# A change to a kernel

A Trainium2 kernel in raw Bass. Each change is traced through the code before it is run; then its result is given, and at the end why.

## The inputs

The reference program's inputs, by name, type and shape:

~~~text
L0_attn_x: float32 [32, 256, 128]
L0_attn_Wq: float32 [128, 128]
L0_attn_bq: float32 [128]
L0_attn_Wk: float32 [128, 128]
L0_attn_bk: float32 [128]
L0_attn_Wv: float32 [128, 128]
L0_attn_bv: float32 [128]
L0_attn_Wo: float32 [128, 128]
L0_attn_bo: float32 [128]
L0_ffn_w1_w: float32 [512, 128]
L0_ffn_w1_s: float32 [512]
L0_ffn_w2_w: float32 [512, 128]
L0_ffn_w2_s: float32 [512]
L0_ffn_h1_w: float32 [512, 512]
L0_ffn_h1_s: float32 [512]
L0_ffn_h2_w: float32 [512, 512]
L0_ffn_h2_s: float32 [512]
L0_ffn_w3_w: float32 [128, 512]
L0_ffn_w3_s: float32 [128]
~~~

## The kernel

This version passes the check below. Parts that the changes do not touch are left out, as marked.

~~~python
from contextlib import ExitStack
import numpy as np
import concourse.bass as bass
from concourse import mybir
F32 = mybir.dt.float32
F32R = mybir.dt.float32r
BF16 = mybir.dt.bfloat16
I32 = mybir.dt.int32
ALU = mybir.AluOpType
ACT = mybir.ActivationFunctionType
AX_X = mybir.AxisListType.X
P = 128
B, T, D = 32, 256, 128
H, HD = 16, 8
FF = 512
KT = FF // P
PAIRS = B // 2
TOK = 2 * T
TT = TOK // P
U, C = 4, 4
BIG = -(2.0 ** 100)
EPS = 1e-5
ROW_DATA, ROW_MAX, ROWS = 4, 28, 30
Q_PARTS, K_PARTS = "hlh", "hhl"
AFTER_S = {
    0: [("gu", 0), ("pv", 1, 3)], 1: [("gu", 1), ("araw", 1), ("ghi", 0)], 2: [("gu", 2), ("atr", 1), ("anorm", 1), ("ghi", 1)],
    3: [("gu", 3), ("ghi", 2)], 4: [("atT", 1), ("ghi", 3), ("table", "gelu")],
    5: [("wo",), ("h", 1, 0)], 6: [("h", 1, 1), ("qx",)], 7: [("h", 1, 2), ("qq",)],
    8: [("h", 1, 3)], 9: [("mT", 0), ("qhi",), ("qstack",)], 10: [("h", 2, 0), ("zt", 1), ("lnstat", 1), ("rstd", 1)],
    11: [("h", 2, 1)], 12: [("lnnorm", 1), ("h", 2, 2)], 13: [("h", 2, 3)], 14: [("qk",), ("table", "exp")],
}
AFTER_ST = {
    0: [("w3",)], 1: [("mT", 1), ("res2",)], 2: [("khi",), ("kstack",), ("qv",)], 4: [("zt", 2), ("lnstat", 2)], 5: [("rstd", 2)],
    6: [("x1t",)], 7: [("lnnorm", 2)], 8: [("xload",), ("x1split",)], 11: [("araw", 0)], 13: [("atr", 0), ("anorm", 0)],
    15: [("atT", 0), ("table", "silu")],
}
HP = H // 2
def make_schedule():
    steps = []
    for n in range(2 * HP):
        steps.append(("s", n // HP, n % HP))
        if n % HP == HP - 1:
            steps.append(("max", n // HP))
        steps += AFTER_S.get(n, [])
    for n in range(2 * HP):
        steps.append(("st", n // HP, n % HP))
        steps.append(("sel", n // HP, n % HP))
        if n % 2 == 1:
            g = n // 2 - 2
            if g >= 0:
# ... lines 51 to 55 left out
SCHEDULE = make_schedule()
STAGE_L = [("pv", 1, 3), ("araw", 1), ("atr", 1), ("anorm", 1), ("atT", 1),
           ("wo",), ("zt", 1), ("lnstat", 1), ("rstd", 1), ("lnnorm", 1), ("x1t",), ("x1split",)]
PAIR_OF_STAGE = {"Q": 1, "A": 0, "L": -1, "F": -2, "X": 2, "T": 0}
def stage_of(s):
    if s in STAGE_L:
        return "L"
    if s[0] in ("qx", "qq", "qhi", "qstack", "qk", "khi", "kstack", "qv"):
        return "Q"
    if s[0] in ("gu", "ghi", "h", "w3", "res2", "zt", "lnstat", "rstd", "lnnorm"):
        return "F"
    return {"xload": "X", "table": "T"}.get(s[0], "A")
F_UNITS = [(n, m) for m in range(KT) for n in ("g", "u")] + [
    ("h", i, m) for i in (1, 2) for m in range(KT)] + [("w3",), ("zt", 2)]
F_BY_ACT = [u for u in F_UNITS if u[0] in "gh"]
ONE_KINDS = ("qx", "qq", "qk", "qv", "mT", "atr", "atT", "wo", "zt", "x1t")
TABLES = [s for s in SCHEDULE if s[0] == "table"]
ONE_UNITS = [s for s in SCHEDULE if s[0] in ONE_KINDS and s != ("zt", 2)]
def build_layer(nc, x, wq, wk, wv, wo, vecs, bv, w1, w2, h1, h2, w3, qrows, krows, out):
    ctx = ExitStack()
    with ctx:
        def sb(name, shape, dt=F32):
            return ctx.enter_context(nc.sbuf_tensor(name, shape, dt))
        def sem(name):
            return ctx.enter_context(nc.semaphore(name))
        class Signal:
            def __init__(self, name, per, unit=1):
                self.sem, self.per, self.unit = sem(name), per, unit
            def wait(self, eng, pair, k=None):
                v = (pair * self.per + (self.per if k is None else k)) * self.unit
                if isinstance(v, int) and v <= 0:
                    return
                eng.wait_ge(self.sem, v)
        wq_sb, wk_sb = sb("wq_sb", [P, D]), sb("wk_sb", [P, D])
        wv_sb, wo_sb = sb("wv_sb", [P, D]), sb("wo_sb", [P, D])
        vec_sb = sb("vec_sb", [P, 4 + 4 * KT])
        bq_scaled = sb("bq_scaled", [P, 1])
        bv_sb = sb("bv_sb", [P, D])
        ident = sb("ident", [P, P])
        ident_bf = sb("ident_bf", [P, P], BF16)
        mask2 = sb("mask2", [P, 2, P], BF16)
        neg_half = sb("neg_half", [P, TT])
        ones_col = sb("ones_col", [P, 1])
        SPLIT = (("w1", FF), ("w2", FF), ("h1", KT * FF), ("h2", KT * FF), ("w3", KT * D))
        w_hi = {n: sb(n + "_hi", [P, c], F32R) for n, c in SPLIT}
        w_lo = {n: sb(n + "_lo", [P, c], F32R) for n, c in SPLIT}
        lo_max = sb("lo_max", [P, sum(c for _, c in SPLIT) // FF])
        lo_all = sb("lo_all", [P, 1])
        lo_flag = sb("lo_flag", [1, 1])
        table_in, table_out = sb("table_in", [1, 1]), sb("table_out", [1, 1])
        x_tok = sb("x_tok", [P, TT, D])
        xT = [sb(f"xT{i}", [P, TOK]) for i in range(2)]
        qk32 = [sb("q32", [P, TOK]), sb("k32", [P, TOK])]
        qk_hi = [sb("q_hi", [P, TOK], F32R), sb("k_hi", [P, TOK], F32R)]
        qk_lo = [sb("q_lo", [P, TOK], F32R), sb("k_lo", [P, TOK], F32R)]
        qs = [sb(f"qs{i}", [P, U, TOK], F32R) for i in range(2)]
        ks = [sb(f"ks{i}", [P, U, TOK], F32R) for i in range(2)]
        vst = [sb(f"vst{i}", [P, TT, U, C, 32]) for i in range(2)]
        mx3 = sb("mx3", [P, C, U, 3])
        m32 = sb("m32", [P, 2, C, U])
        mhl = sb("mhl", [P, 2, C, 2, U])
        mT_sb = sb("mT_sb", [32, T], F32R)
        pt = [sb(f"pt{i}", [P, C, 3 * P]) for i in range(U)]
        raw = sb("raw", [P, TOK])
        rT = sb("rT", [P, 4, P])
        rec = sb("rec", [P, 4, C, 2])
        attn = sb("attn", [P, 2, D])
        attT = sb("attT", [P, TOK])
        zT = [sb(f"zT{i}", [P, TOK]) for i in (1, 2)]
        st6 = [sb(f"st6_{i}", [P, TT, 6]) for i in (1, 2)]
        mv = [sb(f"mv{i}", [P, TT, 2]) for i in (1, 2)]
        ve = [sb(f"ve{i}", [P, TT]) for i in (1, 2)]
        rstd = [sb(f"rstd{i}", [P, TT]) for i in (1, 2)]
        x1 = sb("x1", [P, TT, D])
        x1T = [sb(f"x1T{i}", [P, TOK]) for i in range(2)]
        x1hi, x1lo = sb("x1hi", [P, TOK], F32R), sb("x1lo", [P, TOK], F32R)
        sg = sb("sg", [P, 2, TOK])
        hf = sb("hf", [P, 4, TOK])
        h_hi = [sb(f"hhi{i}", [P, KT, TOK], F32R) for i in range(2)]
        h_lo = [sb(f"hlo{i}", [P, KT, TOK], F32R) for i in range(2)]
        o_tok = sb("o_tok", [P, TT, D])
        ps = ctx.enter_context(nc.psum_tensor("ps", [P, 8, TOK], F32))
        SCORE, FB, PVB, ONE = ((0, 1), (2, 3)), (4, 5), 6, 7
        LN_BANK = (ONE, FB[1])
        proj_in = sem("proj_in")
        rows_in = sem("rows_in")
        ffn_in = sem("ffn_in")
        bq_ready = sem("bq_ready")
        pool_const, vst_zero = sem("pool_const"), sem("vst_zero")
        rows_done = sem("rows_done")
        split_hi, split_lo, split_mx = sem("split_hi"), sem("split_lo"), sem("split_mx")
        lo_summed, lo_product, flag_ready = sem("lo_summed"), sem("lo_product"), sem("flag_ready")
        x_loaded = Signal("x_loaded", 1, 16)
        q_full = Signal("q_full", 4)
        xT_ready = Signal("xT_ready", 1)
        qk32_ready = Signal("qk32_ready", 2)
        qkhi_ready = Signal("qkhi_ready", 2)
        qklo_ready = Signal("qklo_ready", 2)
        v_ready = Signal("v_ready", 2)
        stacked = Signal("stacked", 24, 16)
        s_full = Signal("s_full", 2 * HP)
        s_free = Signal("s_free", 2 * HP)
        m_step = Signal("m_step", 8)
        mT_full = Signal("mT_full", 2)
        mT_ready = Signal("mT_ready", 2)
        m_sent = Signal("m_sent", 8, 16)
        t_full = Signal("t_full", 2 * HP)
        t_free = Signal("t_free", 2 * HP)
        masked = Signal("masked", 2 * HP)
        pv_done = Signal("pv_done", 8)
        raw_ready = Signal("raw_ready", 2)
        at_full = Signal("at_full", 4)
        rT_ready = Signal("rT_ready", 2)
        rec_ready = Signal("rec_ready", 2)
        attn_ready = Signal("attn_ready", 8)
        attT_ready = Signal("attT_ready", 2)
        l_full = Signal("l_full", 3)
        e_full = Signal("e_full", 2)
        f_full = Signal("f_full", 4 * KT)
        f_act = Signal("f_act", len(F_BY_ACT))
        f_dve = Signal("f_dve", KT)
        zT_ready = [Signal(f"zT{i}_ready", 1) for i in (1, 2)]
        ln_stats = [Signal(f"ln{i}_stats", TT) for i in (1, 2)]
        ln_mv = [Signal(f"ln{i}_mv", TT) for i in (1, 2)]
        ln_ve = [Signal(f"ln{i}_ve", 1) for i in (1, 2)]
        ln_rstd = [Signal(f"ln{i}_rstd", 1) for i in (1, 2)]
        ln_part = [Signal(f"ln{i}_part", TT) for i in (1, 2)]
        x1T_ready = Signal("x1T_ready", 1)
        x1hi_ready = Signal("x1hi_ready", 1)
        x1lo_ready = Signal("x1lo_ready", 1)
        h0hi_ready = Signal("h0hi_ready", KT)
# ... lines 187 to 195 left out
        def wait_one(eng, s, t, stages, before):
            uses = [(v, t - 1) for v in ONE_UNITS if stage_of(v) in before]
            uses += [(v, t) for v in ONE_UNITS[:ONE_UNITS.index(s)] if stage_of(v) in stages]
            if uses:
                v, of = uses[-1]
                signal, k = one_read[v]
                signal.wait(eng, of + PAIR_OF_STAGE[stage_of(v)], k)
        def wait_score_banks(eng, n, pair):
            if n < 2:
                t_free.wait(eng, pair - 1, n - 2 + 2 * HP + 1)
            elif n < 2 * HP + 2:
                s_free.wait(eng, pair, n - 1)
            else:
                t_free.wait(eng, pair, n - 2 * HP - 1)
# ... lines 210 to 222 left out
        def first_slot(slot):
            slot(-1, 1, "QX", "")
        def later_slots(eng, slot):
            full = "ALQFX"
            slot(0, 0, "AQX", "QX")
            slot(1, 1, "ALQX", "AQX")
            slot(2, 0, full, "ALQX")
            slot(3, 1, full, full)
            with eng.Fori(0, (PAIRS - 6) // 2) as i:
                slot(2 * i + 4, 0, full, full)
                slot(2 * i + 5, 1, full, full)
            slot(PAIRS - 2, 0, "ALQF", full)
            slot(PAIRS - 1, 1, "ALF", "ALQF")
            slot(PAIRS, 0, "LF", "ALF")
            slot(PAIRS + 1, 1, "F", "LF")
        def steps(t, par, stages):
            for s in SCHEDULE:
                stage = stage_of(s)
                if stage in stages or stage == "T":
                    d = PAIR_OF_STAGE[stage]
                    yield s, t + d, (par + d) % 2
        spare = [hf[:, m, :] for m in range(4)] + [b[:] for b in (x1T[0], zT[0], zT[1], attT, raw)] + [
            b[:].rearrange("p j d -> p (j d)") for b in (x1, o_tok)]
        pieces = [(name, slice(c, c + FF)) for name, cols in SPLIT for c in range(0, cols, FF)]
        staged = [(name, cols, buf) for (name, cols), buf in zip(pieces, spare)]
        assert len(pieces) == len(spare)
        steps_passed = {n: sem("passed_" + n) for n in ("sp", "dve", "pool")}
        def carry(eng, name):
            eng.sem_inc(steps_passed[name], 1)
        block = ctx.enter_context(nc.Block())
        @block.sync
        def _(sp):
            def load_x(q):
                sp.dma_start(x_tok[:], x[q]).then_inc(x_loaded.sem, 16)
            load_x(0)
            for dst, src in ((wq_sb, wq), (vec_sb, vecs), (wk_sb, wk), (wv_sb, wv)):
                sp.dma_start(dst[:], src).then_inc(proj_in, 16)
            sp.dma_start(bv_sb[:], bv.broadcast_to([P, D])).then_inc(proj_in, 16)
            for i, src in enumerate((qrows, krows)):
                sp.dma_start(sg[:, i, :], src).then_inc(rows_in, 16)
            sp.dma_start(wo_sb[:], wo).then_inc(ffn_in, 16)
            src = {"w1": w1, "w2": w2, "h1": h1, "h2": h2, "w3": w3}
            for name, cols, buf in staged:
                sp.dma_start(buf, src[name][:, cols]).then_inc(ffn_in, 16)
            sp.wait_ge(rows_done, ROWS_DONE)
            def slot(t, par, stages, before):
                for s, q, p in steps(t, par, stages):
                    kind = s[0]
                    if kind == "xload":
                        q_full.wait(sp, q - 1, 1)
                        carry(sp, "sp")
                        load_x(q)
                    elif kind in ("qstack", "kstack"):
                        w = ("qstack", "kstack").index(kind)
                        stack = (qs, ks)[w][p]
                        t_full.wait(sp, q - 2)
                        carry(sp, "sp")
                        qklo_ready.wait(sp, q, w + 1)
                        carry(sp, "sp")
                        for part, letter in enumerate((Q_PARTS, K_PARTS)[w]):
                            src = (qk_hi if letter == "h" else qk_lo)[w]
                            for c in range(C):
                                r = 32 * c + ROW_DATA + HD * part
                                sp.dma_start(stack[r:r + HD, :, :].bitcast(F32),
                                             src[32 * c:32 * c + 32, :].bitcast(F32)
                                             ).then_inc(stacked.sem, 16)
                    elif kind == "mT":
                        b = s[1]
                        mT_ready.wait(sp, q, b + 1)
                        carry(sp, "sp")
                        for c in range(C):
                            r = 32 * c + ROW_MAX
                            sp.dma_start(qs[p][r:r + 2, :, b * T:(b + 1) * T].bitcast(F32),
                                         mT_sb[8 * c:8 * c + 8, :].bitcast(F32)).then_inc(m_sent.sem, 16)
                    elif kind == "lnnorm" and s[1] == 2:
                        ln_part[1].wait(sp, q)
                        carry(sp, "sp")
                        sp.dma_start(out[q], o_tok[:]).then_inc(stored.sem, 16)
            first_slot(slot)
            later_slots(sp, slot)
            stored.wait(sp, PAIRS - 1)
        @block.tensor
        def _(pe):
            def slot_program(split_weights):
                def ff_group(acc, name, col, hi, lo, wait_hi, wait_lo):
                    n = len(col)
                    for k in range(n):
                        wait_hi(k)
                        pe.matmul(acc, w_hi[name][:, col[k]:col[k] + P], hi(k), start=(k == 0), stop=False)
                        if split_weights:
                            pe.matmul(acc, w_lo[name][:, col[k]:col[k] + P], hi(k),
                                      start=False, stop=False)
                    for k in range(n):
                        wait_lo(k)
                        last = pe.matmul(acc, w_hi[name][:, col[k]:col[k] + P], lo(k),
                                         start=False, stop=(k == n - 1))
                    return last
                def slot(t, par, stages, before):
                    for s, q, p in steps(t, par, stages):
# ... lines 322 to 324 left out
                        if kind == "qx":
                            x_loaded.wait(pe, q)
                            for j in range(TT):
                                last = pe.transpose(ps[:, ONE, j * P:(j + 1) * P], x_tok[:, j, :], ident[:])
                            last.then_inc(q_full.sem, 1)
                        elif kind in ("qq", "qk"):
                            w = ("qq", "qk").index(kind)
                            xT_ready.wait(pe, q)
                            pe.matmul(ps[:, ONE, :], (wq_sb, wk_sb)[w][:], xT[p][:],
                                      start=True, stop=True).then_inc(q_full.sem, 1)
                        elif kind == "qv":
                            for j in range(TT):
                                last = pe.matmul(ps[:, ONE, j * P:(j + 1) * P], xT[p][:, j * P:(j + 1) * P],
                                                 wv_sb[:], start=True, stop=True)
                            last.then_inc(q_full.sem, 1)
                        elif kind == "s":
                            _, b, n = s
                            u, banks = n // 2, SCORE[n % 2]
                            if (b, n) == (0, 0):
                                stacked.wait(pe, q)
                            wait_score_banks(pe, HP * b + n, q)
                            heads = []
                            for e, bank in enumerate(banks):
                                c = 2 * (n % 2) + e
                                rows = slice(32 * c, 32 * c + ROW_MAX)
                                heads.append((bank, qs[p][rows, u, b * T:(b + 1) * T],
                                              ks[p][rows, u, b * T:(b + 1) * T]))
                            for bank, qr, kr in heads:
                                pe.matmul(ps[:, bank, 0:T], qr[:, P:T], kr, start=True, stop=False,
                                          skip_group_check=True)
                            for bank, qr, kr in heads:
                                pe.matmul(ps[:, bank, T:T + P], qr[:, 0:P], kr[:, 0:P], start=False,
                                          stop=False, skip_group_check=True)
                            for bank, qr, kr in heads:
                                last = pe.matmul(ps[:, bank, P:T + P], ident_bf[:],
                                                 mask2[:].rearrange("p a k -> p (a k)"),
                                                 start=False, stop=True, skip_group_check=True)
                            last.then_inc(s_full.sem, 1)
                        elif kind == "mT":
                            b = s[1]
                            m_step.wait(pe, q, 4 * b + 4)
                            for it in range(2):
                                last = pe.transpose(ps[0:32, ONE, it * P:(it + 1) * P],
                                                    mhl[:, it].rearrange("p c a u -> p (c a u)"), ident[:])
                            last.then_inc(mT_full.sem, 1)
                        elif kind == "st":
                            _, b, n = s
                            u, banks = n // 2, SCORE[n % 2]
                            if n == 0:
                                m_sent.wait(pe, q, 4 * b + 4)
                            wait_score_banks(pe, 2 * HP + HP * b + n, q)
                            for e, bank in enumerate(banks):
                                c = 2 * (n % 2) + e
                                qr = qs[p][32 * c:32 * c + ROWS, u, b * T:(b + 1) * T]
                                kr = ks[p][32 * c:32 * c + ROWS, u, b * T:(b + 1) * T]
                                pe.matmul(ps[:, bank, 0:P], kr[:, P:T], qr[:, P:T], start=True, stop=False,
                                          skip_group_check=True)
                                last = pe.matmul(ps[:, bank, P:P + T], kr[:, 0:P], qr, start=False,
                                                 stop=True, skip_group_check=True)
                            last.then_inc(t_full.sem, 1)
                        elif kind == "pv":
                            _, b, u = s
                            half, odd = u // 2, u % 2
                            masked.wait(pe, q, HP * b + 2 * u + 2)
                            if u == 0:
                                if b == 0:
                                    v_ready.wait(pe, q)
                                raw_ready.wait(pe, q, b)
                            o = half * T
                            for kb in (0, 1):
                                for c in range(C):
                                    acc = ps[32 * c:32 * c + 32, PVB, o + P * kb:o + T]
                                    pr = pt[u][:, c, P:P + T] if kb == 0 else pt[u][:, c, 0:P]
                                    last = pe.matmul(acc, vst[p][:, 2 * b + kb, u, c, :], pr,
                                                     start=(kb == 0 and not odd), stop=(kb == 1 and odd == 1),
                                                     skip_group_check=True)
                            last.then_inc(pv_done.sem, 1)
                        elif kind == "atr":
                            raw_ready.wait(pe, q, s[1] + 1)
                            for j in range(4):
                                last = pe.transpose(ps[:, ONE, j * P:(j + 1) * P], raw[:, j * P:(j + 1) * P],
                                                    ident[:])
                            last.then_inc(at_full.sem, 1)
                        elif kind == "atT":
                            attn_ready.wait(pe, q, 4 * s[1] + 4)
                            for j in range(2):
                                last = pe.transpose(ps[:, ONE, j * P:(j + 1) * P], attn[:, j, :], ident[:])
                            last.then_inc(at_full.sem, 1)
                        elif kind == "wo":
                            attT_ready.wait(pe, q)
                            pe.matmul(ps[:, ONE, :], wo_sb[:], attT[:], start=True, stop=True
                                      ).then_inc(l_full.sem, 1)
                        elif kind == "zt":
# ... lines 418 to 421 left out
                            for j in range(TT):
                                last = pe.transpose(ps[:, LN_BANK[n], j * P:(j + 1) * P],
                                                    zT[n][:, j * P:(j + 1) * P], ident[:])
                            last.then_inc((l_full, e_full)[n].sem, 1)
                        elif kind == "x1t":
                            ln_part[0].wait(pe, q)
                            for j in range(TT):
                                last = pe.transpose(ps[:, ONE, j * P:(j + 1) * P], x1[:, j, :], ident[:])
                            last.then_inc(l_full.sem, 1)
                        elif kind == "gu":
# ... lines 432 to 442 left out
                            def wait_hi(k):
                                if m == 0 and layer == 1:
                                    h0hi_ready.wait(pe, q, k + 1)
                                elif m == 0:
                                    hhi_ready.wait(pe, q, k + 1)
                            def wait_lo(k):
                                if m == 0:
                                    hlo_ready.wait(pe, q, KT * (layer - 1) + k + 1)
# ... lines 451 to 461 left out
                return slot
            pe.wait_ge(pool_const, POOL_CONSTS)
            pe.wait_ge(proj_in, 16 * PROJ_LOADS)
            first_slot(slot_program(split_weights=False))
            pe.wait_ge(lo_summed, 1)
            v_ready.wait(pe, 0)
            pe.matmul(ps[0:1, ONE, 0:1], lo_all[:], ones_col[:], start=True, stop=True).then_inc(lo_product, 1)
            pe.wait_ge(flag_ready, 1)
            flag = pe.value_load(lo_flag[0:1, 0:1].bitcast(I32))
            with pe.If(flag == 0):
                later_slots(pe, slot_program(split_weights=False))
            with pe.Else():
                later_slots(pe, slot_program(split_weights=True))
        @block.scalar
        def _(act):
            act.wait_ge(proj_in, 16 * PROJ_LOADS)
            nc.scalar.mul(bq_scaled[:], vec_sb[:, 0:1], float(HD) ** -0.5).then_inc(bq_ready, 1)
            act.wait_ge(bq_ready, 1)
            act.wait_ge(pool_const, POOL_CONSTS)
            def slot(t, par, stages, before):
                for s, q, p in steps(t, par, stages):
# ... lines 483 to 495 left out
                    elif kind == "st":
                        _, b, n = s
                        u, c = n // 2, 2 * (n % 2)
                        first, last = SCORE[n % 2]
                        t_full.wait(act, q, HP * b + n + 1)
                        if c == 0:
                            pv_done.wait(act, q, U * (b - 1) + u + 1)
                        nc.scalar.activation(pt[u][:, c:c + 2, :], ps[:, first:last + 1, 0:3 * P],
                                             ACT.Exp).then_inc(t_free.sem, 1)
                    elif s == ("araw", 1):
# ... lines 506 to 557 left out
            act.wait_ge(ffn_in, 16 * (1 + len(staged)))
            for name, cols, buf in staged:
                nc.scalar.copy(w_hi[name][:, cols], buf).then_inc(split_hi, 1)
            later_slots(act, slot)
        @block.vector
        def _(dve):
            dve.wait_ge(rows_in, 32)
            for i in range(2):
                for w, stack in enumerate((qs[i], ks[i])):
                    for u in range(U):
                        nc.vector.tensor_copy(stack[:, u, :], sg[:, w, :]).then_inc(rows_done, 1)
            dve.wait_ge(vst_zero, 2)
            for i in range(2):
                for odd in range(2):
                    for j in range(TT):
                        nc.vector.memset(vst[i][:, j, odd::2, :, 16 * odd + HD:16 * odd + HD + 1],
                                         1.0).then_inc(rows_done, 1)
            dve.wait_ge(rows_done, ROWS_DONE)
            dve.wait_ge(proj_in, 16 * PROJ_LOADS)
            dve.wait_ge(pool_const, POOL_CONSTS)
            def slot(t, par, stages, before):
                for s, q, p in steps(t, par, stages):
                    kind = s[0]
                    if kind in ("qhi", "khi"):
                        w = ("qhi", "khi").index(kind)
                        qk32_ready.wait(dve, q, w + 1)
                        stacked.wait(dve, q - 1)
                        nc.vector.tensor_copy(qk_hi[w][:], qk32[w][:]).then_inc(qkhi_ready.sem, 1)
                        qkhi_ready.wait(dve, q, w + 1)
                        nc.vector.tensor_tensor(qk_lo[w][:], qk32[w][:], qk_hi[w][:].bitcast(F32),
                                                ALU.subtract).then_inc(qklo_ready.sem, 1)
                    elif kind == "qv":
                        q_full.wait(dve, q, 4)
                        pv_done.wait(dve, q - 2)
                        pv = ps[:, ONE, :].rearrange("p (j v e c d) -> p j v e c d", j=TT, v=2, e=2, c=C)
                        bb = bv_sb[:].rearrange("p (j v e c d) -> p j v e c d", j=1, v=2, e=2, c=C)
                        vv = vst[p][:].rearrange("p j (v e) c d -> p j v e c d", e=2)
                        for odd in range(2):
                            nc.vector.tensor_tensor(
                                vv[:, :, :, odd, :, 16 * odd:16 * odd + HD],
                                pv[:, :, :, odd],
                                bb[:, :, :, odd].broadcast_to([P, TT, 2, C, HD]),
                                ALU.add).then_inc(v_ready.sem, 1)
                    elif kind == "s":
                        _, b, n = s
                        u, c = n // 2, 2 * (n % 2)
                        first, last = SCORE[n % 2]
                        s_full.wait(dve, q, HP * b + n + 1)
                        if n == 0:
                            m_step.wait(dve, q, 4 * b)
                        nc.vector.tensor_reduce(
                            mx3[:, c:c + 2, u, :],
                            ps[:, first:last + 1, 0:3 * P].rearrange("p e (a k) -> p e a k", a=3),
                            AX_X, ALU.max).then_inc(s_free.sem, 1)
                    elif kind == "max":
                        b = s[1]
                        s_free.wait(dve, q, HP * (b + 1))
                        nc.vector.tensor_tensor(m32[:, 1], mx3[:, :, :, 0], mx3[:, :, :, 1],
                                                ALU.max).then_inc(m_step.sem, 1)
                        nc.vector.tensor_copy(m32[:, 0], mx3[:, :, :, 2]).then_inc(m_step.sem, 1)
                        m_step.wait(dve, q, 4 * b + 2)
                        mT_full.wait(dve, q, b)
                        nc.vector.tensor_scalar(mhl[:, :, :, 0].bitcast(F32R), m32[:], -1.0, None,
                                                ALU.mult).then_inc(m_step.sem, 1)
                        m_step.wait(dve, q, 4 * b + 3)
                        for it in range(2):
                            last = nc.vector.scalar_tensor_tensor(
                                out=mhl[:, it, :, 1], in0=m32[:, it], scalar=-1.0,
                                in1=mhl[:, it, :, 0], op0=ALU.mult, op1=ALU.subtract)
                        last.then_inc(m_step.sem, 1)
                    elif kind == "mT":
                        b = s[1]
                        mT_full.wait(dve, q, b + 1)
                        m_sent.wait(dve, q, 4 * b)
                        nc.vector.tensor_copy(mT_sb[:], ps[0:32, ONE, 0:T]).then_inc(mT_ready.sem, 1)
                    elif s == ("araw", 0):
                        pv_done.wait(dve, q, 4)
                        at_full.wait(dve, q - 1, 3)
                        nc.vector.tensor_copy(raw[:], ps[:, PVB, :]).then_inc(raw_ready.sem, 1)
                    elif kind == "anorm":
                        b = s[1]
                        rT_ready.wait(dve, q, b + 1)
                        rv = rT[:].rearrange("p a (c e k) -> p a c e k", c=C, e=2)
                        nc.vector.reciprocal(rec[:], rv[:, :, :, :, HD]).then_inc(rec_ready.sem, 1)
                        rec_ready.wait(dve, q, b + 1)
                        at_full.wait(dve, q, 2 * b)
                        for half in range(2):
                            for it in range(2):
                                a = 2 * half + it
                                o = attn[:, it, 64 * half:64 * half + 64].rearrange(
                                    "p (e c d) -> p c e d", e=2, c=C)
                                nc.vector.tensor_tensor(
                                    o, rv[:, a, :, :, 0:HD],
                                    rec[:, a].unsqueeze(3).broadcast_to([P, C, 2, HD]),
                                    ALU.mult).then_inc(attn_ready.sem, 1)
                    elif kind == "wo":
                        l_full.wait(dve, q, 1)
                        l_full.wait(dve, q - 1, 2)
                        nc.vector.scalar_tensor_tensor(
                            out=zT[0][:], in0=ps[:, ONE, :], scalar=vec_sb[:, 2:3],
                            in1=xT[p][:], op0=ALU.add, op1=ALU.add).then_inc(zT_ready[0].sem, 1)
                    elif kind == "lnstat":
                        n = s[1] - 1
                        (l_full, e_full)[n].wait(dve, q, 2)
                        ln_part[n].wait(dve, q - 1)
                        for j in range(TT):
                            nc.vector.bn_stats(st6[n][:, j, :], ps[:, LN_BANK[n], j * P:(j + 1) * P]
                                               ).then_inc(ln_stats[n].sem, 1)
                        for j in range(TT):
                            if j == 0:
                                ln_stats[n].wait(dve, q)
                                carry(dve, "dve")
                            nc.vector.bn_aggr(mv[n][:, j, :], st6[n][:, j, :]).then_inc(ln_mv[n].sem, 1)
                    elif kind == "lnnorm":
                        n = s[1] - 1
# ... lines 673 to 678 left out
                        for j in range(TT):
                            nc.vector.tensor_scalar(
                                dst[:, j, :], ps[:, LN_BANK[n], j * P:(j + 1) * P], mv[n][:, j, 0:1],
                                rstd[n][:, j:j + 1], ALU.subtract, ALU.mult).then_inc(ln_part[n].sem, 1)
                    elif kind == "x1split":
                        x1T_ready.wait(dve, q)
                        f_full.wait(dve, q - 1, 2 * KT)
                        nc.vector.tensor_copy(x1hi[:], x1T[p][:]).then_inc(x1hi_ready.sem, 1)
                        x1hi_ready.wait(dve, q)
                        nc.vector.tensor_tensor(x1lo[:], x1T[p][:], x1hi[:].bitcast(F32),
                                                ALU.subtract).then_inc(x1lo_ready.sem, 1)
                    elif kind == "gu":
# ... lines 691 to 694 left out
                        hlo_ready.wait(dve, q, m - 3)
                        nc.vector.scalar_tensor_tensor(
                            out=hf[:, m % 4, :], in0=ps[:, FB[unit[0] == "u"], :],
                            scalar=vec_sb[:, 4 + KT + m:5 + KT + m], in1=sg[:, m % 2, :],
                            op0=ALU.mult, op1=ALU.mult).then_inc(f_dve.sem, 1)
                    elif kind == "res2":
                        e_full.wait(dve, q, 1)
                        e_full.wait(dve, q - 1, 2)
                        nc.vector.scalar_tensor_tensor(
                            out=zT[1][:], in0=ps[:, FB[0], :], scalar=vec_sb[:, 3:4],
                            in1=x1T[p][:], op0=ALU.mult, op1=ALU.add).then_inc(zT_ready[1].sem, 1)
            first_slot(slot)
            dve.wait_ge(ffn_in, 16 * (1 + len(staged)))
            for n, (name, cols, buf) in enumerate(staged):
                dve.wait_ge(split_hi, n + 1)
                nc.vector.tensor_tensor(w_lo[name][:, cols], buf, w_hi[name][:, cols].bitcast(F32),
                                        ALU.subtract).then_inc(split_lo, 1)
                dve.wait_ge(split_lo, n + 1)
                nc.vector.tensor_reduce(lo_max[:, n:n + 1], w_lo[name][:, cols].bitcast(F32), AX_X, ALU.max,
                                        apply_absolute_value=True).then_inc(split_mx, 1)
            dve.wait_ge(split_mx, len(staged))
            nc.vector.tensor_reduce(lo_all[:], lo_max[:], AX_X, ALU.max).then_inc(lo_summed, 1)
            dve.wait_ge(lo_product, 1)
            nc.vector.tensor_copy(lo_flag[:], ps[0:1, ONE, 0:1]).then_inc(flag_ready, 1)
            later_slots(dve, slot)
        @block.gpsimd
        def _(pool):
            nc.gpsimd.memset(ident[:], 0.0).then_inc(pool_const, 1)
            nc.gpsimd.memset(ident_bf[:], 0.0).then_inc(pool_const, 1)
            nc.gpsimd.memset(mask2[:], 0.0).then_inc(pool_const, 1)
            nc.gpsimd.memset(neg_half[:], -0.5).then_inc(pool_const, 1)
            nc.gpsimd.memset(ones_col[:], 1.0).then_inc(pool_const, 1)
            nc.gpsimd.memset(table_in[:], 0.0).then_inc(pool_const, 1)
            pool.wait_ge(pool_const, 6)
            for m in (ident, ident_bf):
                nc.gpsimd.affine_select(out=m[:], in_=m[:], compare_op=ALU.not_equal, fill=1.0, base=0,
                                        pattern=[[-1, P]], channel_multiplier=1).then_inc(pool_const, 1)
            nc.gpsimd.affine_select(out=mask2[:], in_=mask2[:], compare_op=ALU.is_ge, fill=BIG, base=0,
                                    pattern=[[0, 2], [-1, P]], channel_multiplier=1).then_inc(pool_const, 1)
            for i in range(2):
                nc.gpsimd.memset(vst[i][:], 0.0).then_inc(vst_zero, 1)
            def slot(t, par, stages, before):
                for s, q, p in steps(t, par, stages):
                    kind = s[0]
                    if kind == "sel":
                        _, b, n = s
                        u, c = n // 2, 2 * (n % 2)
                        t_free.wait(pool, q, HP * b + n + 1)
                        carry(pool, "pool")
                        diag = pt[u][:, c:c + 2, 0:2 * P]
                        nc.gpsimd.affine_select(out=diag, in_=diag, compare_op=ALU.is_ge, fill=0.0, base=0,
                                                pattern=[[0, 2], [0, 2], [1, P]],
                                                channel_multiplier=-1).then_inc(masked.sem, 1)
                    elif kind == "rstd":
                        n = s[1] - 1
                        ln_mv[n].wait(pool, q)
                        carry(pool, "pool")
                        nc.gpsimd.tensor_scalar(ve[n][:], mv[n][:, :, 1], EPS, None, ALU.add
                                                ).then_inc(ln_ve[n].sem, 1)
                        ln_ve[n].wait(pool, q)
                        nc.gpsimd.tensor_tensor(rstd[n][:], ve[n][:], neg_half[:], ALU.pow
                                                ).then_inc(ln_rstd[n].sem, 1)
                    elif kind in ("gu", "h"):
                        layer, m = (0, s[1]) if kind == "gu" else (s[1], s[2])
                        n = layer * KT + m
                        if layer:
                            hhi_ready.wait(pool, q, n - KT + 1)
                        else:
                            h0hi_ready.wait(pool, q, m + 1)
                        nc.gpsimd.tensor_tensor(h_lo[layer % 2][:, m, :], hf[:, n % 4, :],
                                                h_hi[layer % 2][:, m, :].bitcast(F32),
                                                ALU.subtract).then_inc(hlo_ready.sem, 1)
            first_slot(slot)
            later_slots(pool, slot)
PROJ_LOADS = 5
POOL_CONSTS = 9
ROWS_DONE = 4 * U + 4 * TT
def stack_rows():
    pos = np.tile(np.arange(T), 2).astype(np.float32)
    q = np.zeros((C, 32, TOK), np.float32)
    k = np.zeros((C, 32, TOK), np.float32)
    q[:, 0], k[:, 0] = 1.0, pos
    q[:, 1], k[:, 1] = -pos, 1.0
    for row, edge in ((2, 64), (3, 192)):
        q[:, row], k[:, row] = np.where(pos < edge, BIG, 0.0), (pos >= edge)
    k[:, ROW_MAX:ROW_MAX + 2] = 1.0
    return q.reshape(P, TOK), k.reshape(P, TOK)
def kernel(**inputs):
    import concourse.bacc as _bacc
    from concourse import mybir as _mybir
    from concourse.bass_utils import run_bass_kernel_spmd as _run
    a = {k: np.asarray(v) for k, v in inputs.items()}
    order = np.arange(D).reshape(U, C, HD).transpose(1, 2, 0).reshape(-1)
    def tiles(w):
        o, i = w.shape
        return w.T.reshape(i // P, P, o).transpose(1, 0, 2).reshape(P, -1)
    vecs = np.concatenate(
        [a["L0_attn_bq"][order].reshape(P, 1), a["L0_attn_bk"][order].reshape(P, 1),
         a["L0_attn_bo"].reshape(P, 1), a["L0_ffn_w3_s"].reshape(P, 1)]
        + [a[n].reshape(KT, P).T for n in ("L0_ffn_w1_s", "L0_ffn_w2_s", "L0_ffn_h1_s", "L0_ffn_h2_s")], axis=1)
    qrows, krows = stack_rows()
    arrays = {
        "x": a["L0_attn_x"].reshape(PAIRS, TT, P, D).transpose(0, 2, 1, 3),
        "wq": a["L0_attn_Wq"][order].T, "wk": a["L0_attn_Wk"][order].T,
# ... lines 799 to 803 left out
    }
    nc = _bacc.Bacc("TRN2", target_bir_lowering=False, num_devices=1)
    feed, args = {}, []
    for name, v in arrays.items():
        feed[f"in_{name}"] = np.ascontiguousarray(v)
        args.append(nc.dram_tensor(f"in_{name}", v.shape, _mybir.dt.from_np(v.dtype), kind="ExternalInput").ap())
    out = nc.dram_tensor("out_0", (PAIRS, P, TT, D), F32, kind="ExternalOutput").ap()
# ... lines 811 to 815 left out
~~~

## The check

Each version is built for the chip and then run in the instruction-level simulator with its race detector on. The run must end, and the outputs must be finite and agree with the reference within bounds. A version can fail by a data race, a semaphore race, a deadlock, NaN or inf, wrong values, a read of memory that it has not written, or a refusal by the build. The simulator fills memory that was never written with NaN and refuses most reads of bytes that still belong to an earlier tile.

## Change 1, to the kernel above

~~~diff
--- before.py
+++ after.py
@@ -19,6 +19,7 @@
 TT = TOK // P
 U, C = 4, 4
 BIG = -(2.0 ** 100)
+LOWEST = -3.0e38
 EPS = 1e-5
 ROW_DATA, ROW_MAX, ROWS = 4, 28, 30
 Q_PARTS, K_PARTS = "hlh", "hhl"
@@ -92,8 +93,7 @@
         bq_scaled = sb("bq_scaled", [P, 1])
         bv_sb = sb("bv_sb", [P, D])
         ident = sb("ident", [P, P])
-        ident_bf = sb("ident_bf", [P, P], BF16)
-        mask2 = sb("mask2", [P, 2, P], BF16)
+        causal = sb("causal", [P, T])
         neg_half = sb("neg_half", [P, TT])
         ones_col = sb("ones_col", [P, 1])
         SPLIT = (("w1", FF), ("w2", FF), ("h1", KT * FF), ("h2", KT * FF), ("w3", KT * D))
@@ -111,7 +111,7 @@
         qs = [sb(f"qs{i}", [P, U, TOK], F32R) for i in range(2)]
         ks = [sb(f"ks{i}", [P, U, TOK], F32R) for i in range(2)]
         vst = [sb(f"vst{i}", [P, TT, U, C, 32]) for i in range(2)]
-        mx3 = sb("mx3", [P, C, U, 3])
+        masked_s = sb("masked_s", [P, 2, T])
         m32 = sb("m32", [P, 2, C, U])
         mhl = sb("mhl", [P, 2, C, 2, U])
         mT_sb = sb("mT_sb", [32, T], F32R)
@@ -155,7 +155,7 @@
         stacked = Signal("stacked", 24, 16)
         s_full = Signal("s_full", 2 * HP)
         s_free = Signal("s_free", 2 * HP)
-        m_step = Signal("m_step", 8)
+        m_step = Signal("m_step", 4)
         mT_full = Signal("mT_full", 2)
         mT_ready = Signal("mT_ready", 2)
         m_sent = Signal("m_sent", 8, 16)
@@ -353,16 +353,12 @@
                                 pe.matmul(ps[:, bank, 0:T], qr[:, P:T], kr, start=True, stop=False,
                                           skip_group_check=True)
                             for bank, qr, kr in heads:
-                                pe.matmul(ps[:, bank, T:T + P], qr[:, 0:P], kr[:, 0:P], start=False,
-                                          stop=False, skip_group_check=True)
-                            for bank, qr, kr in heads:
-                                last = pe.matmul(ps[:, bank, P:T + P], ident_bf[:],
-                                                 mask2[:].rearrange("p a k -> p (a k)"),
-                                                 start=False, stop=True, skip_group_check=True)
+                                last = pe.matmul(ps[:, bank, T:T + P], qr[:, 0:P], kr[:, 0:P], start=False,
+                                                 stop=True, skip_group_check=True)
                             last.then_inc(s_full.sem, 1)
                         elif kind == "mT":
                             b = s[1]
-                            m_step.wait(pe, q, 4 * b + 4)
+                            m_step.wait(pe, q, 2 * b + 2)
                             for it in range(2):
                                 last = pe.transpose(ps[0:32, ONE, it * P:(it + 1) * P],
                                                     mhl[:, it].rearrange("p c a u -> p (c a u)"), ident[:])
@@ -604,22 +600,20 @@
                         first, last = SCORE[n % 2]
                         s_full.wait(dve, q, HP * b + n + 1)
                         if n == 0:
-                            m_step.wait(dve, q, 4 * b)
-                        nc.vector.tensor_reduce(
-                            mx3[:, c:c + 2, u, :],
-                            ps[:, first:last + 1, 0:3 * P].rearrange("p e (a k) -> p e a k", a=3),
-                            AX_X, ALU.max).then_inc(s_free.sem, 1)
+                            m_step.wait(dve, q, 2 * b)
+                        for e, bank in enumerate((first, last)):
+                            for it, cols, mask in ((1, slice(0, T), causal[:]), (0, slice(T, T + P), causal[:, P:T])):
+                                part = nc.vector.tensor_tensor_reduce(
+                                    masked_s[:, it, 0:cols.stop - cols.start], ps[:, bank, cols], mask, 1.0, LOWEST,
+                                    ALU.add, ALU.max, m32[:, it, c + e, u:u + 1])
+                        part.then_inc(s_free.sem, 1)
                     elif kind == "max":
                         b = s[1]
                         s_free.wait(dve, q, HP * (b + 1))
-                        nc.vector.tensor_tensor(m32[:, 1], mx3[:, :, :, 0], mx3[:, :, :, 1],
-                                                ALU.max).then_inc(m_step.sem, 1)
-                        nc.vector.tensor_copy(m32[:, 0], mx3[:, :, :, 2]).then_inc(m_step.sem, 1)
-                        m_step.wait(dve, q, 4 * b + 2)
                         mT_full.wait(dve, q, b)
                         nc.vector.tensor_scalar(mhl[:, :, :, 0].bitcast(F32R), m32[:], -1.0, None,
                                                 ALU.mult).then_inc(m_step.sem, 1)
-                        m_step.wait(dve, q, 4 * b + 3)
+                        m_step.wait(dve, q, 2 * b + 1)
                         for it in range(2):
                             last = nc.vector.scalar_tensor_tensor(
                                 out=mhl[:, it, :, 1], in0=m32[:, it], scalar=-1.0,
@@ -720,17 +714,15 @@
         @block.gpsimd
         def _(pool):
             nc.gpsimd.memset(ident[:], 0.0).then_inc(pool_const, 1)
-            nc.gpsimd.memset(ident_bf[:], 0.0).then_inc(pool_const, 1)
-            nc.gpsimd.memset(mask2[:], 0.0).then_inc(pool_const, 1)
+            nc.gpsimd.memset(causal[:], 0.0).then_inc(pool_const, 1)
             nc.gpsimd.memset(neg_half[:], -0.5).then_inc(pool_const, 1)
             nc.gpsimd.memset(ones_col[:], 1.0).then_inc(pool_const, 1)
             nc.gpsimd.memset(table_in[:], 0.0).then_inc(pool_const, 1)
-            pool.wait_ge(pool_const, 6)
-            for m in (ident, ident_bf):
-                nc.gpsimd.affine_select(out=m[:], in_=m[:], compare_op=ALU.not_equal, fill=1.0, base=0,
-                                        pattern=[[-1, P]], channel_multiplier=1).then_inc(pool_const, 1)
-            nc.gpsimd.affine_select(out=mask2[:], in_=mask2[:], compare_op=ALU.is_ge, fill=BIG, base=0,
-                                    pattern=[[0, 2], [-1, P]], channel_multiplier=1).then_inc(pool_const, 1)
+            pool.wait_ge(pool_const, 5)
+            nc.gpsimd.affine_select(out=ident[:], in_=ident[:], compare_op=ALU.not_equal, fill=1.0, base=0,
+                                    pattern=[[-1, P]], channel_multiplier=1).then_inc(pool_const, 1)
+            nc.gpsimd.affine_select(out=causal[:], in_=causal[:], compare_op=ALU.is_ge, fill=BIG, base=P,
+                                    pattern=[[-1, T]], channel_multiplier=1).then_inc(pool_const, 1)
             for i in range(2):
                 nc.gpsimd.memset(vst[i][:], 0.0).then_inc(vst_zero, 1)
             def slot(t, par, stages, before):
@@ -767,7 +759,7 @@
             first_slot(slot)
             later_slots(pool, slot)
 PROJ_LOADS = 5
-POOL_CONSTS = 9
+POOL_CONSTS = 7
 ROWS_DONE = 4 * U + 4 * TT
 def stack_rows():
     pos = np.tile(np.arange(T), 2).astype(np.float32)
~~~

### Trace

1. The diff, in order.
 - New constant `LOWEST = -3.0e38`.
 - `ident_bf` and `mask2` go, and `causal` [P, 256] fp32 comes in.
 - `mx3` goes, and `masked_s` [P, 2, 256] fp32 comes in.
 - `m_step` goes from 8 to 4 per pair.
 - PE `s`: the mask matmul is dropped, and the T:T+P matmul takes `stop=True`.
 - PE `mT`: the wait becomes 2b+2.
 - DVE `s`: four `tensor_tensor_reduce` instructions replace one `tensor_reduce`, with outputs in `masked_s` and `m32`.
 - DVE `max`: two instructions and one wait are removed.
 - Pool: five memsets and two selects remain, with `POOL_CONSTS = 7`.

2. Constants. Memsets of `ident`, `causal`, `neg_half`, `ones_col` and `table_in` give 5, which meets `pool.wait_ge(pool_const, 5)`. The two selects bring the count to 7. DVE executes `dve.wait_ge(pool_const, POOL_CONSTS)` before its first slot, so `causal` is complete before it is read. The removed names appear in no printed line; parts of `kernel`, `make_schedule`, `slot` and `wait_f_bank` are left out and are not guessed at.

3. Does the mask have the right shape? The select keeps 0 where p + 128 - k >= 0 and fills -(2^100) elsewhere. For it=1, PSUM columns 0:256 hold queries 128+p against keys 0..255. At p=0, keys 0..128 stay; at p=127, all 256 stay. For it=0, columns 256:384 hold queries p against keys 0..127. `causal[:, P:T]` has k = 128+j, so j <= p stays. Both are causal. The output widths are 256 and 128, equal to the input widths. A masked score plus an edge term is about -2^101, finite in fp32 and above `LOWEST`. The values agree with the old path.

4. PSUM bits. The first matmul on a bank has `start=True`, which by the Trainium skill's PSUM page clears the bits of the whole 2 KiB bank on the quadrants it writes. The second writes columns 256:384 with `start=False`, finds clear bits and overwrites. Columns 0:256 now have no closing stop. Previously columns 0:128 had none either and were read; `last_mm` has no hardware effect according to that page. Dropping the third matmul leaves no stale addition, and `s_full` is still incremented once per step by the last matmul.

5. `m_step` counts. Each `max` now increments once at the multiply and once at the second `scalar_tensor_tensor`, making 2 per b and 4 per pair. For pair 0, b=0, the value goes to 1 and DVE waits for 1; it then goes to 2 and PE `mT` waits for 2. For b=1, DVE waits for 2 at n=0, then for 3, and PE waits for 4. Pair 7, b=1 gives 28+3 and 28+4. The last pair, 15, ends at 64. No cycle arises, and all increments come from one engine.

6. `m32` now has a direct writer. Steps n=0..7 of a block fill u = n//2, c = 2(n%2)+e and both it values, so all 32 columns per partition are covered. `max` waits `s_free` at 8(b+1) before reading them. At the next block's n=0, `m_step.wait(dve, q, 2 * b)` waits for the readers in `max` before overwriting. The write-after-read on `m32` is therefore guarded by a real completion count.

7. Operands. Each new instruction takes one PSUM tensor and one SBUF tensor, within the limit of one tensor input from PSUM. Outputs are fp32 SBUF. The accumulator slice `u:u+1` is [P, 1]. All start at partition 0, so the mixed-quadrant hang does not apply. The positional order scale, initial value, op0, op1, accumulator matches the evident intent; the Trainium skill does not say what the builder's signature is.

8. Can the score banks be released early? Only the fourth instruction increments `s_free`. The engine queue is strict FIFO, and the kernel already relies on a last-instruction increment for the pair of `scalar_tensor_tensor` writes read by PE. PE therefore does not overwrite bank `first` before its two reads. That place closes.

9. What orders writes to `masked_s`? Pair 0, b=0, n=0 issues these:
 - e=0, it=1 writes `masked_s[:, 1, 0:256]`;
 - e=0, it=0 writes `masked_s[:, 0, 0:128]`;
 - e=1, it=1 writes `masked_s[:, 1, 0:256]` again;
 - e=1, it=0 writes `masked_s[:, 0, 0:128]` again.
 The first three carry no increment, and no wait stands between any of them. The third can start while the first has no recorded completion, yet both write the same 1024 bytes per partition.

10. Does a cross-engine chain close it at step boundaries? n=1 waits `s_full` = 2. PE's step n=1 waits on `t_free` of the previous pair, not on `s_free` of n=0. For n=2, PE waits `s_free` at 1, so n=2 is ordered behind n=0 but not behind n=1. The same holds for a middle step and for n=7. In pair 0, b=0, adjacent steps are unordered too, and inside one step there is no chain at all.

11. Is a same-engine overlap treated as ordered here? Issue order on a queue does not show that the earlier instruction is complete when the later one is issued. The VectorE page says that the pipeline flush is no visibility fence and that a same-engine read after write needs a semaphore; it does not state the rule for two writes. The kernel's own code is telling: `mx3` was touched only by DVE, yet n=0 waited on DVE's own `m_step` before rewriting it. Printed DVE rewrites such as `mT_sb`, `st6`, `rec` and `x1hi` all sit behind completion waits. `masked_s` is the one rewritten DVE buffer with none. Nobody reads it, so the values do not suffer, but the two accesses remain unordered for a race detector.

12. Weighing. Mask, counters, PSUM bits, `m32` guards and constants all hold. The remaining fault candidate is the write-after-write on `masked_s[:, 1, :]`, met at the first score step, on every schedule. The doubt is whether two in-order writes from one engine count as ordered. If they do, the version should pass, since the riskiest live access, the direct `m32` write, is closed by `m_step.wait(dve, q, 2 * b)`. The forecast leans to a data race on `masked_s`.

Verdict before the run: it fails with a data race (chance of passing: 40 in 100).

### Result

The version was refused by the build.

~~~text
AssertionError: ran out of SBUF while allocating tensor o_tok (dt.float32[128, 4, 128]); need 2048B, have 608B (base=228736, top=229344)
  line 803, in kernel: build_layer(nc, *args, out)
  line 136, in build_layer: o_tok = sb("o_tok", [P, TT, D])
  line 79, in sb: return ctx.enter_context(nc.sbuf_tensor(name, shape, dt))
~~~

## Trying a fix

The message names `o_tok`, [128, 4, 128] fp32: it needs 4 * 128 * 4 = 2048 B per partition, and 608 B remain, so 1440 B are missing. The change frees 256 B (`ident_bf`), 512 B (`mask2`) and 192 B (`mx3`), 960 B in all. It adds 1024 B for `causal` and 2048 B for `masked_s`, a net 2112 B. `o_tok` is merely the allocation that meets the limit; the `masked_s` line sets it off. A repair must recover at least 1440 B. No line reads `masked_s`; only the maxima in `m32` are used. Shrinking `causal` cannot suffice. Each masked sum can return to its own PSUM columns, which have no later reader in the printed code. This removes the whole buffer and its repeated writes.

~~~diff
--- before.py
+++ after.py
@@ -112,5 +112,4 @@
         ks = [sb(f"ks{i}", [P, U, TOK], F32R) for i in range(2)]
         vst = [sb(f"vst{i}", [P, TT, U, C, 32]) for i in range(2)]
-        masked_s = sb("masked_s", [P, 2, T])
         m32 = sb("m32", [P, 2, C, U])
         mhl = sb("mhl", [P, 2, C, 2, U])
@@ -605,5 +604,5 @@
                             for it, cols, mask in ((1, slice(0, T), causal[:]), (0, slice(T, T + P), causal[:, P:T])):
                                 part = nc.vector.tensor_tensor_reduce(
-                                    masked_s[:, it, 0:cols.stop - cols.start], ps[:, bank, cols], mask, 1.0, LOWEST,
+                                    ps[:, bank, cols], ps[:, bank, cols], mask, 1.0, LOWEST,
                                     ALU.add, ALU.max, m32[:, it, c + e, u:u + 1])
                         part.then_inc(s_free.sem, 1)
~~~

Removing 2048 B leaves 2656 B before `o_tok` and 608 B after it. Each instruction rewrites only the fp32 PSUM columns that it reads, and the four ranges of a step are disjoint. `s_full` precedes these writes and `s_free` follows them, so reuse of the bank stays guarded. The next matmul there has `start=True`. The remaining risk is the signature and support of `tensor_tensor_reduce`, which the first build never reached. Chance of passing: 77 in 100.

The patched version passed the check.

The run confirms that both edits together cure the SBUF overflow for the check, and that the build accepts `tensor_tensor_reduce` as called. The patched version was not run on a chip. It adds no order and keeps the fp32 `causal` mask and the fused maximum. It gives up the unmasked scores in `ps`, which nothing printed reads afterwards. It does not show whether the rewrites of `masked_s` would have been reported.

## Why change 1 failed

The `sb` tensors live together, so their bytes per partition add up against one limit. The Trainium skill's SBUF page puts it at 224 KiB less 16 KiB of DMA scratch, about 208 KiB usable. Before the change nothing but a margin protected these lines: `o_tok` fitted with 672 bytes to spare, less than the change's growth.

On a chip. The build refuses this version, so no program exists and nothing reaches a chip.

The trace in hindsight. No step added up SBUF. Step 1 lists `causal` [P, 256] fp32 and `masked_s` [P, 2, 256] fp32, and step 7 checks operands, but the space was assumed to be available.

The printed shapes show otherwise. Without padding, the `sb` lines of the kernel before the change sum to 211876 bytes per partition, against about 212,800. The change brings the sum to 213988, which is about 1,200 over before any padding.

Steps 9 to 12 made the unordered rewrites of `masked_s` the forecast. Step 12 is false where it calls them the remaining fault candidate and says that the version should pass if they count as ordered: the build refuses it either way. No run tested that suspicion, because the build stopped first. The patched version does not have it: `masked_s` is gone, and the four outputs of a step go to different columns or banks of `ps`.

To carry over. When a change adds or widens SBUF tensors, add up the bytes per partition of all tensors that live together, padding included, against about 208 KiB. Well-ordered accesses do not help a kernel whose tensors do not fit.
